# Thinning the semaphore waits of the L1 cross-attention pipeline (K/V load gate, ScalarE splits and evacuations, VectorE rotate, TensorE scores, transposes and weigh_v)

A Trainium2 kernel in raw Bass, reviewed for correctness before it was run.

## The reference

~~~python
import numpy as np
import jax
import jax.numpy as jnp
def _softmax(x, axis=-1):
    return jax.nn.softmax(x, axis=axis)
def _gelu(x):
    return jax.nn.gelu(x, approximate=True)
def _silu(x):
    return jax.nn.silu(x)
def _sigmoid(x):
    return jax.nn.sigmoid(x)
def _layernorm(x, axis=-1, eps=1e-05):
    m = jnp.mean(x, axis=axis, keepdims=True)
    v = jnp.var(x, axis=axis, keepdims=True)
    return (x - m) / jnp.sqrt(v + eps)
def _scatter_add(tgt, idx, src, axis=0):
    return tgt.at[idx].add(src)
def _segment_sum(src, seg, n):
    return jax.ops.segment_sum(src, seg, n)
kernel_name = 'mk_flamingo_gated_d2_seqx_r8_498774'
def setup_inputs(seed: int=0):
    np.random.seed(seed)
    _w = jnp.asarray
    def _rec_inputs():
        import jax
        import jax.numpy as jnp
        _rk = jax.random.key(seed)
        x = 0.0001212 + 1 * jax.random.normal(jax.random.fold_in(_rk, 1), (8, 128, 512), jnp.float32)
        _lenS = 128 - jax.random.randint(jax.random.fold_in(_rk, 7), (8,), 0, max(1, 128 // 4) + 1, jnp.int32)
        _lenS2 = 128 - jax.random.randint(jax.random.fold_in(_rk, 8), (8,), 0, max(1, 128 // 4) + 1, jnp.int32)
        _ctx_4096P = jax.random.normal(jax.random.fold_in(_rk, 11), (8, 16, 512), jnp.float32)
        _ctx_4096c = jax.random.dirichlet(jax.random.fold_in(_rk, 511), 0.3 * jnp.ones((16,), jnp.float32), (8, 128))
        _ctx_4096t = jnp.einsum('bsk,bkd->bsd', _ctx_4096c, _ctx_4096P)
        _ctx_4096t = _ctx_4096t * jax.lax.rsqrt(jnp.mean(jnp.square(_ctx_4096t)) + 1e-12) * 0.953939
        ctx_4096 = -0.000125008 + 0.999885 * (_ctx_4096t + 0.3 * jax.random.normal(jax.random.fold_in(_rk, 611), (8, 128, 512), jnp.float32))
        _validS = jnp.arange(128)[None, :] < _lenS[:, None]
        _validS2 = jnp.arange(128)[None, :] < _lenS2[:, None]
        _causal = jnp.tril(jnp.ones((128, 128), dtype=bool))
        mask_BxSxS2_ff1 = jnp.where(jnp.ones((8, 128, 128), dtype=bool), 1.0, 0.0).astype(jnp.float32)
        _g = jax.random.normal(jax.random.fold_in(_rk, 9001), (2, 2), jnp.float32)
        _g = jnp.sign(_g) * jnp.maximum(jnp.abs(_g), 1.0) + (_g == 0) * 1.0
        g_xattn = _g[0]
        g_ffn = _g[1]
        return (x, ctx_4096, mask_BxSxS2_ff1, g_xattn, g_ffn)
    x, ctx_4096, mask_BxSxS2_ff1, g_xattn, g_ffn = _rec_inputs()
    def _L0_xattn_setup():
        import jax, jax.numpy as jnp
        import numpy as np
        N, C, S = (16, 64, 512)
        rng = jax.random.key(seed)
        k1, k2, k3 = jax.random.split(rng, 3)
        return {'key': jax.random.normal(k1, (N, C, S), dtype=jnp.float32), 'value': jax.random.normal(k2, (N, C, S), dtype=jnp.float32), 'query': jax.random.normal(k3, (N, C, S), dtype=jnp.float32)}
    _L0_xattn_all = _L0_xattn_setup()
    _L0_xattn_in = {k: v for k, v in _L0_xattn_all.items() if k in ()}
    del _L0_xattn_all
    def _L0_ffn_setup():
        import jax, jax.numpy as jnp
        import numpy as np
        BLOCK = 32
        EMAX = 2
        def _quant_elem(x, mbits):
            emin = 0.0
            max_norm = (2.0 - 2.0 ** (-mbits)) * 2.0 ** EMAX
            ax = jnp.abs(x)
            e = jnp.floor(jnp.log2(jnp.maximum(ax, 2.0 ** (-30))))
            e = jnp.maximum(e, emin)
            step = jnp.exp2(e - mbits)
            q = jnp.round(x / step) * step
            return jnp.clip(q, -max_norm, max_norm)
        def _mx_quant(x, mbits):
            s = x.shape
            xb = x.reshape(s[:-1] + (s[-1] // BLOCK, BLOCK))
            amax = jnp.max(jnp.abs(xb), axis=-1, keepdims=True)
            shared_exp = jnp.floor(jnp.log2(jnp.where(amax > 0, amax, 1.0))) - EMAX
            scale = jnp.exp2(shared_exp)
            q = _quant_elem(xb / scale, mbits) * scale
            return q.reshape(s)
        def _mx_linear(x, w):
            xq = _mx_quant(x, 3)
            wq = _mx_quant(w, 1)
            return jnp.matmul(xq, wq.T)
        key = jax.random.key(seed)
        k1, k2, k3, k4 = jax.random.split(key, 4)
        B, L, H, I = (2, 256, 512, 1376)
        return {'x': jax.random.normal(k1, (B, L, H), dtype=jnp.float32), 'w_gate': jax.random.normal(k2, (I, H), dtype=jnp.float32) * 0.02, 'w_up': jax.random.normal(k3, (I, H), dtype=jnp.float32) * 0.02, 'w_down': jax.random.normal(k4, (H, I), dtype=jnp.float32) * 0.02}
    _L0_ffn_all = _L0_ffn_setup()
    _L0_ffn_in = {k: v for k, v in _L0_ffn_all.items() if k in ('w_gate', 'w_up', 'w_down')}
    del _L0_ffn_all
    def _L1_xattn_setup():
        import jax, jax.numpy as jnp
        import numpy as np
        N_Q_HEADS = 32
        N_KV_HEADS = 8
        D_MODEL = 512
        D_K = 128
        D_V = 128
        ROPE_BASE = 10000.0
        def _rope(x):
            d = x.shape[-1]
            s = x.shape[2]
            inv_freq = 1.0 / ROPE_BASE ** (jnp.arange(0, d, 2, dtype=jnp.float32) / d)
            ang = jnp.arange(s, dtype=jnp.float32)[:, None] * inv_freq[None, :]
            cos = jnp.concatenate([jnp.cos(ang), jnp.cos(ang)], axis=-1)[None, None]
            sin = jnp.concatenate([jnp.sin(ang), jnp.sin(ang)], axis=-1)[None, None]
            x1, x2 = (x[..., :d // 2], x[..., d // 2:])
            rot = jnp.concatenate([-x2, x1], axis=-1)
            return x * cos + rot * sin
        key = jax.random.key(seed)
        ks = jax.random.split(key, 8)
        bs, s = (2, 128)
        inp = {'query': jax.random.normal(ks[0], (bs, s, D_MODEL), dtype=jnp.float32), 'key': jax.random.normal(ks[1], (bs, s, D_MODEL), dtype=jnp.float32), 'value': jax.random.normal(ks[2], (bs, s, D_MODEL), dtype=jnp.float32), 'mask': jnp.ones((bs, s, s), dtype=jnp.float32), 'wq': jax.random.normal(ks[3], (D_MODEL, N_Q_HEADS * D_K), dtype=jnp.float32) * 0.02, 'wk': jax.random.normal(ks[4], (D_MODEL, N_KV_HEADS * D_K), dtype=jnp.float32) * 0.02, 'wv': jax.random.normal(ks[5], (D_MODEL, N_KV_HEADS * D_V), dtype=jnp.float32) * 0.02, 'wo': jax.random.normal(ks[6], (N_Q_HEADS * D_V, D_MODEL), dtype=jnp.float32) * 0.02}
        return inp
    _L1_xattn_all = _L1_xattn_setup()
    _L1_xattn_in = {k: v for k, v in _L1_xattn_all.items() if k in ('wq', 'wk', 'wv', 'wo')}
    del _L1_xattn_all
    def _L1_ffn_setup():
        import jax, jax.numpy as jnp
        import numpy as np
        def sparsemax(z):
            E = z.shape[-1]
            z_sorted = -jnp.sort(-z, axis=-1)
            z_cum = jnp.cumsum(z_sorted, axis=-1)
            k = jnp.arange(1, E + 1, dtype=z.dtype)
            support = 1.0 + k * z_sorted > z_cum
            k_z = jnp.sum(support, axis=-1, keepdims=True)
            tau_sum = jnp.take_along_axis(z_cum, k_z.astype(jnp.int32) - 1, axis=-1)
            tau = (tau_sum - 1.0) / k_z.astype(z.dtype)
            return jnp.maximum(z - tau, 0.0)
        key = jax.random.key(seed)
        ks = jax.random.split(key, 6)
        B, S, D_IN, D_OUT, E, R = (8, 256, 512, 512, 8, 16)
        x = jax.random.normal(ks[0], (B, S, D_IN), dtype=jnp.float32)
        W_base = jax.random.normal(ks[1], (D_OUT, D_IN), dtype=jnp.float32) * D_IN ** (-0.5)
        b_base = jax.random.normal(ks[2], (D_OUT,), dtype=jnp.float32) * 0.01
        W_router = jax.random.normal(ks[3], (E, D_IN), dtype=jnp.float32) * D_IN ** (-0.5)
        b_router = jnp.zeros((E,), dtype=jnp.float32)
        lora_A = jax.random.normal(ks[4], (E, D_IN, R), dtype=jnp.float32) * D_IN ** (-0.5)
        lora_B = jnp.zeros((E, R, D_OUT), dtype=jnp.float32)
        return {'x': x, 'W_base': W_base, 'b_base': b_base, 'W_router': W_router, 'b_router': b_router, 'lora_A': lora_A, 'lora_B': lora_B}
    _L1_ffn_all = _L1_ffn_setup()
    _L1_ffn_in = {k: v for k, v in _L1_ffn_all.items() if k in ('W_base', 'b_base', 'W_router', 'b_router', 'lora_A', 'lora_B')}
    del _L1_ffn_all
    return {'x': x, 'ctx_4096': ctx_4096, 'mask_BxSxS2_ff1': mask_BxSxS2_ff1, 'g_xattn': g_xattn, 'g_ffn': g_ffn, 'L0_ffn_w_gate': _L0_ffn_in['w_gate'], 'L0_ffn_w_up': _L0_ffn_in['w_up'], 'L0_ffn_w_down': _L0_ffn_in['w_down'], 'L1_xattn_wq': _L1_xattn_in['wq'], 'L1_xattn_wk': _L1_xattn_in['wk'], 'L1_xattn_wv': _L1_xattn_in['wv'], 'L1_xattn_wo': _L1_xattn_in['wo'], 'L1_ffn_W_base': _L1_ffn_in['W_base'], 'L1_ffn_b_base': _L1_ffn_in['b_base'], 'L1_ffn_W_router': _L1_ffn_in['W_router'], 'L1_ffn_b_router': _L1_ffn_in['b_router'], 'L1_ffn_lora_A': _L1_ffn_in['lora_A'], 'L1_ffn_lora_B': _L1_ffn_in['lora_B']}
def reference(x, ctx_4096, mask_BxSxS2_ff1, g_xattn, g_ffn, L0_ffn_w_gate, L0_ffn_w_up, L0_ffn_w_down, L1_xattn_wq, L1_xattn_wk, L1_xattn_wv, L1_xattn_wo, L1_ffn_W_base, L1_ffn_b_base, L1_ffn_W_router, L1_ffn_b_router, L1_ffn_lora_A, L1_ffn_lora_B):
    import jax
    import jax.numpy as jnp
    def _L0_xattn_ref(key, value, query):
        import jax, jax.numpy as jnp
        import numpy as np
        N, C, S = (16, 64, 512)
        KC = key.shape[1]
        sim = jnp.einsum('ncs,nds->ncd', key, query) * KC ** (-0.5)
        sim = jax.nn.softmax(sim, axis=1)
        context = jnp.einsum('ncd,nds->ncs', sim, value)
        return context
    def _L0_ffn_ref(x, w_gate, w_up, w_down):
        import jax, jax.numpy as jnp
        import numpy as np
        BLOCK = 32
        EMAX = 2
        def _quant_elem(x, mbits):
            emin = 0.0
            max_norm = (2.0 - 2.0 ** (-mbits)) * 2.0 ** EMAX
            ax = jnp.abs(x)
            e = jnp.floor(jnp.log2(jnp.maximum(ax, 2.0 ** (-30))))
            e = jnp.maximum(e, emin)
            step = jnp.exp2(e - mbits)
            q = jnp.round(x / step) * step
            return jnp.clip(q, -max_norm, max_norm)
        def _mx_quant(x, mbits):
            s = x.shape
            xb = x.reshape(s[:-1] + (s[-1] // BLOCK, BLOCK))
            amax = jnp.max(jnp.abs(xb), axis=-1, keepdims=True)
            shared_exp = jnp.floor(jnp.log2(jnp.where(amax > 0, amax, 1.0))) - EMAX
            scale = jnp.exp2(shared_exp)
            q = _quant_elem(xb / scale, mbits) * scale
            return q.reshape(s)
        def _mx_linear(x, w):
            xq = _mx_quant(x, 3)
            wq = _mx_quant(w, 1)
            return jnp.matmul(xq, wq.T)
        gate = _mx_linear(x, w_gate)
        up = _mx_linear(x, w_up)
        inter = jax.nn.silu(gate) * up
        return _mx_linear(inter, w_down)
    def _L1_xattn_ref(query, key, value, mask, wq, wk, wv, wo):
        import jax, jax.numpy as jnp
        import numpy as np
        N_Q_HEADS = 32
        N_KV_HEADS = 8
        D_MODEL = 512
        D_K = 128
        D_V = 128
        ROPE_BASE = 10000.0
        def _rope(x):
            d = x.shape[-1]
            s = x.shape[2]
            inv_freq = 1.0 / ROPE_BASE ** (jnp.arange(0, d, 2, dtype=jnp.float32) / d)
            ang = jnp.arange(s, dtype=jnp.float32)[:, None] * inv_freq[None, :]
            cos = jnp.concatenate([jnp.cos(ang), jnp.cos(ang)], axis=-1)[None, None]
            sin = jnp.concatenate([jnp.sin(ang), jnp.sin(ang)], axis=-1)[None, None]
            x1, x2 = (x[..., :d // 2], x[..., d // 2:])
            rot = jnp.concatenate([-x2, x1], axis=-1)
            return x * cos + rot * sin
        bs, s, _ = query.shape
        g = N_Q_HEADS // N_KV_HEADS
        q = (query @ wq).reshape(bs, s, N_Q_HEADS, D_K).transpose(0, 2, 1, 3)
        k = (key @ wk).reshape(bs, s, N_KV_HEADS, D_K).transpose(0, 2, 1, 3)
        v = (value @ wv).reshape(bs, s, N_KV_HEADS, D_V).transpose(0, 2, 1, 3)
        q = _rope(q)
        k = _rope(k)
        scale = jnp.sqrt(jnp.float32(D_K))
        qg = q.reshape(bs, N_KV_HEADS, g, s, D_K)
        scores = jnp.einsum('bhgqd,bhkd->bhgqk', qg, k) / scale
        masked = jnp.where(mask[:, None, None].astype(bool), scores, -1000000000.0)
        w = jax.nn.softmax(masked, axis=-1)
        out = jnp.einsum('bhgqk,bhkd->bhgqd', w, v)
        out = out.reshape(bs, N_Q_HEADS, s, D_V).transpose(0, 2, 1, 3).reshape(bs, s, N_Q_HEADS * D_V)
        return out @ wo
    def _L1_ffn_ref(x, W_base, b_base, W_router, b_router, lora_A, lora_B):
        import jax, jax.numpy as jnp
        import numpy as np
        def sparsemax(z):
            E = z.shape[-1]
            z_sorted = -jnp.sort(-z, axis=-1)
            z_cum = jnp.cumsum(z_sorted, axis=-1)
            k = jnp.arange(1, E + 1, dtype=z.dtype)
            support = 1.0 + k * z_sorted > z_cum
            k_z = jnp.sum(support, axis=-1, keepdims=True)
            tau_sum = jnp.take_along_axis(z_cum, k_z.astype(jnp.int32) - 1, axis=-1)
            tau = (tau_sum - 1.0) / k_z.astype(z.dtype)
            return jnp.maximum(z - tau, 0.0)
        base_out = jnp.einsum('bsd,od->bso', x, W_base) + b_base
        logits = jnp.einsum('bsd,ed->bse', x, W_router) + b_router
        weights = sparsemax(logits)
        h = jnp.einsum('bsd,edr->bser', x, lora_A)
        expert_out = jnp.einsum('bser,bse,ero->bso', h, weights, lora_B)
        return base_out + expert_out
    x = x + jnp.tanh(g_xattn[0]) * _L0_xattn_ref(ctx_4096, ctx_4096, _layernorm(x, axis=-1))
    x = x + jnp.tanh(g_ffn[0]) * _L0_ffn_ref(_layernorm(x, axis=-1), L0_ffn_w_gate, L0_ffn_w_up, L0_ffn_w_down)
    x = x + jnp.tanh(g_xattn[1]) * _L1_xattn_ref(_layernorm(x, axis=-1), ctx_4096, ctx_4096, mask_BxSxS2_ff1, L1_xattn_wq, L1_xattn_wk, L1_xattn_wv, L1_xattn_wo)
    x = x + jnp.tanh(g_ffn[1]) * _L1_ffn_ref(_layernorm(x, axis=-1), L1_ffn_W_base, L1_ffn_b_base, L1_ffn_W_router, L1_ffn_b_router, L1_ffn_lora_A, L1_ffn_lora_B)
    return x
_drawn_inputs = setup_inputs
def setup_inputs(seed=0):
    import zlib
    import numpy as np
    out = dict(_drawn_inputs(seed))
    spreads = {'g_ffn': (-1.0, 0.2), 'L1_ffn_b_router': (0.0, 0.29), 'L1_ffn_lora_B': (0.0, 0.1)}
    factors = {'L1_xattn_wq': 3.918, 'L1_xattn_wk': 3.899, 'L1_ffn_b_base': 8.0}
    for name, (base, spread) in spreads.items():
        noise = np.random.default_rng([zlib.crc32(name.encode()), seed]).standard_normal(out[name].shape)
        drawn = base * np.exp(spread * noise) if base else spread * noise
        out[name] = jnp.asarray(drawn.astype(out[name].dtype))
    for name, factor in factors.items():
        out[name] = (out[name] * factor).astype(out[name].dtype)
    return out
~~~

## The kernel before

This version passed the check below.

Parts that the change does not touch are left out, as marked.

~~~python
from contextlib import ExitStack
import concourse.bass as bass
from concourse import mybir
from concourse.alu_op_type import AluOpType as ALU
ACT = mybir.ActivationFunctionType
F32 = mybir.dt.float32
F32R = mybir.dt.float32r
BF16 = mybir.dt.bfloat16
FP8 = mybir.dt.float8e4
I32 = mybir.dt.int32
AX_X = mybir.AxisListType.X
P = 128
B = 8
S = 128
T = B * S
D = 512
C = D // P
HQ, G, DH = 32, 8, 128
R = HQ // G
HALF = T // 2
INTER = 1376
IC = -(-INTER // P)
ILAST = INTER - (IC - 1) * P
BLK = 32
E, RANK = 8, 16
EPS = 1e-5
EXP_BITS = 0x7F800000
TINY = 2.0 ** -100
L0_SCALE = float(S) ** -0.5
L1_SCALE = float(DH) ** -0.5
BIG = 1.5e38
def build(nc, x, ctx_in, mask, g_xattn, g_ffn, w_gate, w_up, w_down, wq, wk, wv, wo,
          W_base, b_base, W_router, b_router, lora_A, lora_B, table, out):
    kt_dram = nc.dram_tensor("kt_scratch", (G, DH, T), F32).ap()
    v_dram = nc.dram_tensor("v_scratch", (B, S, G * DH), F32).ap()
    xf = x
    root = ExitStack()
    with root:
        def sem(name):
            return root.enter_context(nc.semaphore(name))
        def alloc(stack, name, shape, dt):
            return stack.enter_context(nc.sbuf_tensor(name, shape, dt))
        def bank(stack, name, shape, dt):
            return stack.enter_context(nc.psum_tensor(name, shape, dt))
# ... lines 45 to 87 left out
        with ExitStack() as mid:
            wguT = alloc(mid, "wguT", [P, 2, C, INTER], BF16)
            wdT = alloc(mid, "wdT", [P, IC, D], BF16)
            with ExitStack() as st:
# ... lines 92 to 105 left out
                WQ = INTER
# ... lines 107 to 110 left out
                NB = INTER // BLK
# ... lines 112 to 132 left out
                NT = IC + C
                STEPS = 16
# ... lines 135 to 144 left out
                def _(sp):
# ... lines 146 to 178 left out
                    for t in range(STEPS):
# ... lines 180 to 183 left out
                        sp.wait_ge(s_krot, t + 1)
                        g, half = 4 * (t // 8) + (t % 8) // 2, t % 2
                        sp.dma_start(kt_dram[g, :, half * HALF:(half + 1) * HALF], k_rot[:, :]).then_inc(s_kst, 16)
                        sp.wait_ge(s_vev, t + 1)
                        sp.dma_start(v_dram[t % 8, :, (t // 8) * 512:(t // 8 + 1) * 512], v_out[:, :]).then_inc(s_vst, 16)
# ... lines 189 to 423 left out
            with ExitStack() as st:
                NBX = D // BLK
                NBI = INTER // BLK
# ... lines 427 to 443 left out
                NTL = [(0, 512), (512, 512), (1024, INTER - 1024)]
# ... lines 445 to 504 left out
                    def x_from_psum(b):
                        act.wait_ge(s_xqT, b + 1)
                        if b:
                            act.wait_ge(s_gu, 3 * b)
                        act.activation(x_qT[:, :, :], bxt.rearrange("p (c s) -> p c s", c=C), ACT.Copy).then_inc(s_xqTc, 1)
                    x_from_psum(0)
                    for s in range(B + 2):
                        if s < B:
                            for i, (o, n) in enumerate(NTL):
                                q = 3 * s + i
                                act.wait_ge(s_gu, q + 1)
                                if q >= 2:
                                    act.wait_ge(s_mul, q - 1)
                                act.activation(sil[:, q % 2, 0:n], gu[q % 2][0][:, 0:n], ACT.Silu).then_inc(s_sil, 1)
                        if 1 <= s <= B:
                            b = s - 1
                            act.wait_ge(s_iqT, b + 1)
                            if b:
                                act.wait_ge(s_dn, b)
                            act.activation(i_qT[:, 0:8, :], bit[0][:, :].rearrange("p (c s) -> p c s", c=8), ACT.Copy)
                            act.activation(i_qT[:, 8:10, :], bit[1][:, 0:256].rearrange("p (c s) -> p c s", c=2), ACT.Copy)
                            act.activation(i_qT[0:ILAST, 10, :], bit[1][0:ILAST, 256:384], ACT.Copy).then_inc(s_iqTc, 1)
                        if s + 1 < B:
                            x_from_psum(s + 1)
                        if s >= 2:
                            b = s - 2
                            act.wait_ge(s_n2T, b + 1)
                            act.activation(xT_hi[:, :, b * P:(b + 1) * P], bn2[:, :].rearrange("p (c s) -> p c s", c=C),
                                           ACT.Copy).then_inc(s_n2hi, 1)
                @blk.tensor
                def _(pe):
                    def transpose_x(b):
                        pe.wait_ge(s_xq, b + 1)
                        for c in range(C):
                            last = pe.transpose(bxt[:, c * P:(c + 1) * P], x_q[:, c * P:(c + 1) * P], ident16[:, :])
                        last.then_inc(s_xqT, 1)
                    transpose_x(0)
                    for s in range(B + 2):
                        if s < B:
                            pe.wait_ge(s_xqTc, s + 1)
                            for i, (o, n) in enumerate(NTL):
                                q = 3 * s + i
                                if q >= 2:
                                    pe.wait_ge(s_mul, q - 1)
                                for j in range(2):
                                    for c in range(C):
                                        last = pe.matmul(gu[q % 2][j][:, 0:n], x_qT[:, c, :], wguT[:, j, c, o:o + n],
                                                         start=(c == 0), stop=(c == C - 1))
                                last.then_inc(s_gu, 1)
                        if 1 <= s <= B:
                            b = s - 1
                            pe.wait_ge(s_iq, b + 1)
                            for i in range(IC):
                                n = ILAST if i == IC - 1 else P
                                last = pe.transpose(bit[i // 8][0:n, (i % 8) * P:(i % 8 + 1) * P],
                                                    i_q[:, i * P:i * P + n], ident16[:, :])
                            last.then_inc(s_iqT, 1)
                            pe.wait_ge(s_iqTc, b + 1)
                            if b:
                                pe.wait_ge(s_res1, b)
                            for i in range(IC):
                                n = ILAST if i == IC - 1 else P
                                last = pe.matmul(bd[:, :], i_qT[0:n, i, :], wdT[0:n, i, :], start=(i == 0), stop=(i == IC - 1))
                            last.then_inc(s_dn, 1)
                        if s + 1 < B:
                            transpose_x(s + 1)
                        if s >= 2:
                            b = s - 2
                            pe.wait_ge(s_n2, b + 1)
                            if b:
                                pe.wait_ge(s_n2lo, b)
                            for c in range(C):
                                last = pe.transpose(bn2[:, c * P:(c + 1) * P], xn2[:, c * P:(c + 1) * P], ident)
                            last.then_inc(s_n2T, 1)
        with ExitStack() as st:
            WIN = 16
            NWIN = G * B // WIN
            kt_sb = alloc(st, "kt_sb", [P, 2, T], F32)
            v_sb = alloc(st, "v_sb", [P, 2, B, DH], F32)
            wq_raw = alloc(st, "wq_raw", [P, 2, C, DH], F32)
            wq_hi = alloc(st, "wq_hi", [P, R, C, DH], F32R)
            wq_lo = alloc(st, "wq_lo", [P, R, C, DH], F32R)
            wo_raw = alloc(st, "wo_raw", [P, 2, D], F32)
            wo_hi = alloc(st, "wo_hi", [P, 2, R, D], F32R)
            wo_lo = alloc(st, "wo_lo", [P, 2, R, D], F32R)
            qT = alloc(st, "qT", [P, 2, R, HALF], F32)
            q_swap = alloc(st, "q_swap", [P, HALF], F32)
            q_t1 = alloc(st, "q_t1", [P, HALF], F32)
            q_t2 = alloc(st, "q_t2", [P, HALF], F32)
            sc_m = alloc(st, "sc_m", [P, R, S], F32)
            pr = alloc(st, "pr", [P, R, S], F32)
            pn = alloc(st, "pn", [P, R, S], F32)
            nmax = alloc(st, "nmax", [P, 2, R], F32)
            rsum = alloc(st, "rsum", [P, R], F32)
            rinv = alloc(st, "rinv", [P, R], F32)
            pT = alloc(st, "pT", [P, R, S], F32)
            oT_hi = alloc(st, "oT_hi", [P, R, S], F32R)
            oT_lo = alloc(st, "oT_lo", [P, R, S], F32R)
            b_s = [bank(st, f"c_s{i}", [P, 512], F32) for i in range(2)]
            b_q = [bank(st, f"c_q{i}", [P, 512], F32) for i in range(2)]
            b_pt = bank(st, "c_pt", [P, 512], F32)
            b_ot = bank(st, "c_ot", [P, 512], F32)
            b_o = [bank(st, f"c_o{i}", [P, 512], F32) for i in range(2)]
            s_kv = [sem("s_kv0"), sem("s_kv1")]
            s_wqraw = [sem("s_wqraw0"), sem("s_wqraw1")]
            s_woraw = [sem("s_woraw0"), sem("s_woraw1")]
            s_wqhi, s_wqlo, s_wohi, s_wolo = (sem(n) for n in ("s_wqhi", "s_wqlo", "s_wohi", "s_wolo"))
            s_qmm, s_qswap, s_qt1, s_qt2, s_qrot = (sem(n) for n in ("s_qmm", "s_qswap", "s_qt1", "s_qt2", "s_qrot"))
            s_sc, s_msk, s_mx0, s_mx, s_ex, s_ri, s_nrm = (sem(n) for n in ("s_sc", "s_msk", "s_mx0", "s_mx", "s_ex", "s_ri", "s_nrm"))
            s_pT, s_pTc, s_oT, s_ohi, s_olo, s_o, s_acc = (sem(n) for n in ("s_pT", "s_pTc", "s_oT", "s_ohi", "s_olo", "s_o", "s_acc"))
            blk = st.enter_context(nc.Block())
            @blk.sync
            def _(sp):
                def load_wq(slot, g, h):
                    sp.dma_start(wq_raw[:, slot, :, :],
                                 wq[:, bass.ds((g * R + h) * DH, DH)].rearrange("(c p) n -> p c n", p=P))\
                      .then_inc(s_wqraw[slot], 16)
                def load_wo(slot, g, h):
                    sp.dma_start(wo_raw[:, slot, :], wo[bass.ds((g * R + h) * DH, DH), :]).then_inc(s_woraw[slot], 16)
                def load_kv(par, g):
                    sp.dma_start(kt_sb[:, par, :], kt_dram[bass.ds(g, 1), :, :].rearrange("a p t -> p (a t)")).then_inc(s_kv[par], 16)
                    sp.dma_start(v_sb[:, par, :, :], v_dram[:, :, bass.ds(g * DH, DH)].rearrange("b p d -> p b d"))\
                      .then_inc(s_kv[par], 16)
                def weights_of(g, w0):
                    for h0 in (0, 2):
                        for h in (h0, h0 + 1):
                            sp.wait_ge(s_wqlo, w0 + h - 1)
                            load_wq(h % 2, g, h)
                        for h in (h0, h0 + 1):
                            sp.wait_ge(s_wolo, w0 + h - 1)
                            load_wo(h % 2, g, h)
                load_wq(0, 0, 0)
                load_wq(1, 0, 1)
                load_kv(0, 0)
                load_wo(0, 0, 0)
                load_wo(1, 0, 1)
                for h in (2, 3):
                    sp.wait_ge(s_wqlo, h - 1)
                    load_wq(h % 2, 0, h)
                for h in (2, 3):
                    sp.wait_ge(s_wolo, h - 1)
                    load_wo(h % 2, 0, h)
                def window(k, last):
                    for j in range(1 if last else 2):
                        g = 2 * k + 1 + j
                        if j:
                            sp.wait_ge(s_o, 16 * k + 8)
                        else:
                            sp.wait_ge(s_o, 16 * k)
                        load_kv((1 + j) % 2, g)
                        weights_of(g, 8 * k + 4 * (1 + j))
                with sp.Fori(0, NWIN - 1) as k:
                    window(k, False)
                window(NWIN - 1, True)
            @blk.gpsimd
            def _(pool):
                def sin_part(u):
                    pool.wait_ge(s_qswap, u + 1)
                    pool.wait_ge(s_qrot, u)
                    pool.tensor_tensor(q_t2[:, :].rearrange("p (b s) -> p b s", s=S),
                                       q_swap[:, :].rearrange("p (b s) -> p b s", s=S),
                                       sin_t.unsqueeze(1).broadcast_to([P, B // 2, S]), ALU.mult).then_inc(s_qt2, 1)
                def normalise(n):
                    pool.wait_ge(s_ri, n + 1)
                    pool.wait_ge(s_pT, n)
                    pool.tensor_tensor(pn[:, :, :], pr[:, :, :], rinv[:, :].unsqueeze(2).broadcast_to([P, R, S]),
                                       ALU.mult).then_inc(s_nrm, 1)
                for u in range(4):
                    sin_part(u)
                normalise(0)
                sin_part(4)
                def window(k, last):
                    for j in range(1, WIN + 1):
                        n = WIN * k + j
                        if not (last and j == WIN):
                            normalise(n)
                        if not (last and j + 4 >= WIN):
                            sin_part(n + 4)
                with pool.Fori(0, NWIN - 1) as k:
                    window(k, False)
                window(NWIN - 1, True)
            @blk.scalar
            def _(act):
                def wq_split(w, h):
                    act.wait_ge(s_wqraw[h % 2], 8 * w + 16 - 8 * (h % 2))
                    act.activation(wq_hi[:, h, :, :], wq_raw[:, h % 2, :, :], ACT.Copy).then_inc(s_wqhi, 1)
                def wo_split(w, h, par):
                    act.wait_ge(s_woraw[h % 2], 8 * w + 16 - 8 * (h % 2))
                    act.activation(wo_hi[:, par, h, :], wo_raw[:, h % 2, :], ACT.Copy).then_inc(s_wohi, 1)
                def swap(u, par):
                    act.wait_ge(s_qmm, u + 1)
                    act.wait_ge(s_qt2, u)
                    act.activation(q_swap[0:64, :], b_q[par][64:128, :], ACT.Copy)
                    act.activation(q_swap[64:128, :], b_q[par][0:64, :], ACT.Copy).then_inc(s_qswap, 1)
                def exps(n):
                    act.wait_ge(s_mx, n + 1)
                    act.wait_ge(s_nrm, n)
                    for h in range(R):
                        last = act.activation(pr[:, h, :], sc_m[:, h, :], ACT.Exp, bias=nmax[:, 1, h:h + 1], scale=L1_SCALE,
                                              accum_out=rsum[:, h:h + 1])
                    last.then_inc(s_ex, 1)
                def back(m):
                    act.wait_ge(s_pT, m + 1)
                    act.wait_ge(s_oT, m)
                    act.activation(pT[:, :, :], b_pt[:, :].rearrange("p (h s) -> p h s", h=R), ACT.Copy).then_inc(s_pTc, 1)
                def out_hi(m):
                    act.wait_ge(s_oT, m + 1)
                    act.wait_ge(s_o, m)
                    act.activation(oT_hi[:, :, :], b_ot[:, :].rearrange("p (h s) -> p h s", h=R), ACT.Copy).then_inc(s_ohi, 1)
                for h in range(R):
                    wq_split(h, h)
                for h in range(R):
                    wo_split(h, h, 0)
                for u in range(4):
                    swap(u, u % 2)
                exps(0)
                swap(4, 0)
                def window(k, last):
                    for j in range(1, WIN + 1):
                        n = WIN * k + j
                        b = j % 8
                        w = 8 * k + 4 * (j // 8 + 1)
                        final = last and j >= 8
                        if 1 <= b <= 4 and not final:
                            act.wait_ge(s_qmm, 8 * (2 * k + j // 8) + 4 + b)
                            wq_split(w + b - 1, b - 1)
                        if b >= 4 and not final:
                            act.wait_ge(s_o, WIN * k + 8 * (j // 8))
                            wo_split(w + b - 4, b - 4, (j // 8 + 1) % 2)
                        back(n - 1)
                        if not (last and j == WIN):
                            exps(n)
                        out_hi(n - 1)
                        if not (last and j + 4 >= WIN):
                            swap(n + 4, j % 2)
                with act.Fori(0, NWIN - 1) as k:
                    window(k, False)
                window(NWIN - 1, True)
            @blk.vector
            def _(dve):
                def wq_split(w, h):
                    dve.wait_ge(s_wqhi, w + 1)
                    dve.tensor_tensor(wq_lo[:, h, :, :], wq_raw[:, h % 2, :, :], wq_hi[:, h, :, :].bitcast(F32),
                                      ALU.subtract).then_inc(s_wqlo, 1)
                def wo_split(w, h, par):
                    dve.wait_ge(s_wohi, w + 1)
                    dve.tensor_tensor(wo_lo[:, par, h, :], wo_raw[:, h % 2, :], wo_hi[:, par, h, :].bitcast(F32),
                                      ALU.subtract).then_inc(s_wolo, 1)
                def cos_part(u, par):
                    dve.wait_ge(s_qswap, u + 1)
                    dve.wait_ge(s_qrot, u)
                    dve.tensor_tensor(q_t1[:, :].rearrange("p (b s) -> p b s", s=S),
                                      b_q[par][:, :].rearrange("p (b s) -> p b s", s=S),
                                      cos_t.unsqueeze(1).broadcast_to([P, B // 2, S]), ALU.mult).then_inc(s_qt1, 1)
                def rotate(u, half, h, reads):
                    dve.wait_ge(s_qt1, u + 1)
                    dve.wait_ge(s_qt2, u + 1)
                    dve.wait_ge(s_sc, reads)
                    dve.tensor_tensor(qT[:, half, h, :], q_t1[:, :], q_t2[:, :], ALU.add).then_inc(s_qrot, 1)
                def mask_and_max(n, par, b):
                    dve.wait_ge(s_sc, n + 1)
                    dve.wait_ge(s_ex, n)
                    dve.tensor_tensor(sc_m[:, :, :], b_s[par][:, :].rearrange("p (h s) -> p h s", h=R),
                                      mask_lim[:, b, :].unsqueeze(1).broadcast_to([P, R, S]), ALU.min).then_inc(s_msk, 1)
                    dve.wait_ge(s_msk, n + 1)
                    dve.tensor_reduce(nmax[:, 0, :], sc_m[:, :, :], AX_X, ALU.max).then_inc(s_mx0, 1)
                    dve.wait_ge(s_mx0, n + 1)
                    dve.tensor_scalar(nmax[:, 1, :], nmax[:, 0, :], -L1_SCALE, None, ALU.mult).then_inc(s_mx, 1)
                def recip(n):
                    dve.wait_ge(s_ex, n + 1)
                    dve.wait_ge(s_nrm, n)
                    dve.reciprocal(rinv[:, :], rsum[:, :]).then_inc(s_ri, 1)
                def out_lo(m):
                    dve.wait_ge(s_ohi, m + 1)
                    dve.tensor_tensor(oT_lo[:, :, :], b_ot[:, :].rearrange("p (h s) -> p h s", h=R),
                                      oT_hi[:, :, :].bitcast(F32), ALU.subtract).then_inc(s_olo, 1)
                def residual(m, par, b):
                    dve.wait_ge(s_o, m + 1)
                    dve.scalar_tensor_tensor(x_res[:, b, :], b_o[par][:, :], tg[:, 1:2], x_res[:, b, :],
                                             ALU.mult, ALU.add).then_inc(s_acc, 1)
                dve.drain().then_inc(s_acc, 2)
                for h in range(R):
                    wq_split(h, h)
                for h in range(R):
                    wo_split(h, h, 0)
                for u in range(4):
                    cos_part(u, u % 2)
                    rotate(u, 0, u, 0)
                mask_and_max(0, 0, 0)
                recip(0)
                cos_part(4, 0)
                rotate(4, 1, 0, 0)
                def window(k, last):
                    for j in range(1, WIN + 1):
                        n = WIN * k + j
                        b = j % 8
                        w = 8 * k + 4 * (j // 8 + 1)
                        final = last and j >= 8
                        if 1 <= b <= 4 and not final:
                            wq_split(w + b - 1, b - 1)
                        if b >= 4 and not final:
                            wo_split(w + b - 4, b - 4, (j // 8 + 1) % 2)
                        if not (last and j == WIN):
                            mask_and_max(n, j % 2, b)
                        out_lo(n - 1)
                        if not (last and j == WIN):
                            recip(n)
                        if not (last and j + 4 >= WIN):
                            u8 = (j + 4) % 8
                            cos_part(n + 4, j % 2)
                            rotate(n + 4, u8 // 4, u8 % 4, n - u8 % 4)
                        residual(n - 1, (j - 1) % 2, (j - 1) % 8)
                with dve.Fori(0, NWIN - 1) as k:
                    window(k, False)
                window(NWIN - 1, True)
            @blk.tensor
            def _(pe):
                def scores(n, par, b, g2, q_ready, kv_ready):
                    pe.wait_ge(s_qrot, q_ready)
                    pe.wait_ge(s_kv[g2], kv_ready)
                    if not isinstance(n, int) or n >= 2:
                        pe.wait_ge(s_msk, n - 1)
                    for h in range(R):
                        last = pe.matmul(b_s[par][:, h * S:(h + 1) * S], qT[:, b // 4, h, (b % 4) * S:(b % 4 + 1) * S],
                                         kt_sb[:, g2, b * S:(b + 1) * S], start=True, stop=True)
                    last.then_inc(s_sc, 1)
                def queries(u, par, half, h, w, part):
                    if part == 0:
                        pe.wait_ge(s_wqlo, w)
                        if not isinstance(u, int) or u >= 2:
                            pe.wait_ge(s_qt1, u - 1)
                    toks = slice(half * HALF, (half + 1) * HALF)
                    for c in ((0, 1), (2, 3))[part]:
                        last = product3(pe, b_q[par][:, :], (wq_hi[:, h, c, :], wq_lo[:, h, c, :]),
                                        (xT_hi[:, c, toks], xT_lo[:, c, toks]), c == 0, c == C - 1)
                    if part == 1:
                        last.then_inc(s_qmm, 1)
                def transposes(m):
                    pe.wait_ge(s_nrm, m + 1)
                    pe.wait_ge(s_pTc, m)
                    for h in range(R):
                        last = pe.transpose(b_pt[:, h * S:(h + 1) * S], pn[:, h, :], ident)
                    last.then_inc(s_pT, 1)
                def weigh_v(m, g2, b):
                    pe.wait_ge(s_pTc, m + 1)
                    pe.wait_ge(s_olo, m)
                    pe.matmul(b_ot[:, :], v_sb[:, g2, b, :], pT[:, :, :], start=True, stop=True).then_inc(s_oT, 1)
                def project(m, par, g2, w):
                    pe.wait_ge(s_olo, m + 1)
                    pe.wait_ge(s_wolo, w)
                    pe.wait_ge(s_acc, m + 1)
                    for h in range(R):
                        last = product3(pe, b_o[par][:, :], (oT_hi[:, h, :], oT_lo[:, h, :]),
                                        (wo_hi[:, g2, h, :], wo_lo[:, g2, h, :]), h == 0, h == R - 1)
                    last.then_inc(s_o, 1)
                for u in range(4):
                    queries(u, u % 2, 0, u, u + 1, 0)
                    queries(u, u % 2, 0, u, u + 1, 1)
                scores(0, 0, 0, 0, 4, 32)
                queries(4, 0, 1, 0, 4, 0)
                queries(4, 0, 1, 0, 4, 1)
                def window(k, last):
                    for j in range(1, WIN + 1):
                        n = WIN * k + j
                        m = n - 1
                        b, g2 = j % 8, (j // 8) % 2
                        gp, bp = ((j - 1) // 8) % 2, (j - 1) % 8
                        if not (last and j == WIN):
                            scores(n, j % 2, b, g2, 16 * k + 8 * (j // 8) + 4 * (b // 4) + 4,
                                   32 * (k + (2 if j == WIN else 1)))
                        transposes(m)
                        unit = not (last and j + 4 >= WIN)
                        u8 = (j + 4) % 8
                        args = (n + 4, j % 2, u8 // 4, u8 % 4, 8 * k + 4 * ((j + 4) // 8) + u8 % 4 + 1)
                        if unit:
                            queries(*args, 0)
                        weigh_v(m, gp, bp)
                        if unit:
                            queries(*args, 1)
                        project(m, (j - 1) % 2, gp, 8 * k + 4 * ((j - 1) // 8) + 4)
                with pe.Fori(0, NWIN - 1) as k:
                    window(k, False)
                window(NWIN - 1, True)
        with ExitStack() as st:
            ER = E * RANK
            NRT = E + ER
            wb_raw = alloc(st, "wb_raw", [P, C, D], F32)
            wb_hi = alloc(st, "wb_hi", [P, C, D], F32R)
            wb_lo = alloc(st, "wb_lo", [P, C, D], F32R)
            wr_raw = alloc(st, "wr_raw", [E, D], F32)
            ra = alloc(st, "ra", [P, C, NRT], F32)
            ra_hi = alloc(st, "ra_hi", [P, C, NRT], F32R)
            ra_lo = alloc(st, "ra_lo", [P, C, NRT], F32R)
            lb = alloc(st, "lb", [P, D], F32)
            bias_b = alloc(st, "bias_b", [P, D], F32)
            bias_r = alloc(st, "bias_r", [P, E], F32)
            kvec = alloc(st, "kvec", [P, E], F32)
            one8 = alloc(st, "one8", [P, E], F32)
            lg = alloc(st, "lg", [P, NRT], F32)
            z = alloc(st, "z", [P, 8, E], F32)
            sc1 = alloc(st, "sc1", [P, 4], F32)
            hw = alloc(st, "hw", [P, E, RANK], F32)
            hwT = alloc(st, "hwT", [P, P], F32)
            tmp = alloc(st, "tmp", [P, D], F32)
            y = alloc(st, "y", [P, 2, D], F32)
            b_w = bank(st, "d_w", [P, 512], F32)
            b_x = bank(st, "d_x", [P, 512], F32)
            b_r = bank(st, "d_r", [P, 512], F32)
            b_h = bank(st, "d_h", [P, 512], F32)
            b_y = [bank(st, f"d_y{i}", [P, 512], F32) for i in range(2)]
            s_dw, s_dr, s_da, s_db, s_dbias = (sem(n) for n in ("s_dw", "s_dr", "s_da", "s_db", "s_dbias"))
            s_wbT, s_wbhi, s_wblo, s_rT, s_rTc, s_rahi, s_ralo = (sem(n) for n in ("s_wbT", "s_wbhi", "s_wblo", "s_rT", "s_rTc", "s_rahi", "s_ralo"))
            s_n3, s_n3T, s_n3hi, s_n3lo = (sem(n) for n in ("s_n3", "s_n3T", "s_n3hi", "s_n3lo"))
            s_lg, s_hw, s_hT, s_hTc, s_y, s_yo = (sem(n) for n in ("s_lg", "s_hw", "s_hT", "s_hTc", "s_y", "s_yo"))
            s_out = [sem("s_out0"), sem("s_out1")]
            s_kv8 = sem("s_kv8")
            blk = st.enter_context(nc.Block())
            @blk.sync
            def _(sp):
                sp.dma_start(wb_raw[:, :, :], W_base.rearrange("(o p) n -> p o n", p=P)).then_inc(s_dw, 16)
                sp.dma_start(wr_raw[:, :], W_router).then_inc(s_dr, 16)
                for e in range(E):
                    sp.dma_start(ra[:, :, E + e * RANK:E + (e + 1) * RANK],
                                 lora_A[e].rearrange("(c p) r -> p c r", p=P)).then_inc(s_da, 16)
                sp.dma_start(lb[:, :], lora_B.rearrange("e r o -> (e r) o")).then_inc(s_db, 16)
                sp.dma_start(bias_b[:, :], b_base.rearrange("(a n) -> a n", a=1).broadcast_to([P, D])).then_inc(s_dbias, 16)
                sp.dma_start(bias_r[:, :], b_router.rearrange("(a n) -> a n", a=1).broadcast_to([P, E])).then_inc(s_dbias, 16)
                for b in range(B):
                    sp.wait_ge(s_yo, b + 1)
                    sp.dma_start(out[b], y[:, b % 2, :]).then_inc(s_out[b % 2], 16)
                for o in s_out:
                    sp.wait_ge(o, 16 * B // 2)
            @blk.gpsimd
            def _(pool):
                pool.memset(one8[:, :], 1.0)
                for e in range(E):
                    last = pool.memset(kvec[:, e:e + 1], float(e + 1))
                last.then_inc(s_kv8, 1)
                for _i in range(B):
                    power(pool)
            @blk.tensor
            def _(pe):
                pe.wait_ge(s_dr, 16)
                for c in range(C):
                    last = pe.transpose(b_r[:, c * E:(c + 1) * E], wr_raw[:, c * P:(c + 1) * P], ident[0:E, 0:E])
                last.then_inc(s_rT, 1)
                pe.wait_ge(s_dw, 16)
                for c in range(C):
                    if c:
                        pe.wait_ge(s_wblo, c)
                    for o in range(C):
                        last = pe.transpose(b_w[:, o * P:(o + 1) * P], wb_raw[:, o, c * P:(c + 1) * P], ident)
                    last.then_inc(s_wbT, 1)
                for s in range(B + 1):
                    if s < B:
                        pe.wait_ge(s_n3, s + 1)
                        if s:
                            pe.wait_ge(s_n3lo, s)
                        for c in range(C):
                            last = pe.transpose(b_x[:, c * P:(c + 1) * P], xn[:, c * P:(c + 1) * P], ident)
                        last.then_inc(s_n3T, 1)
                        pe.wait_ge(s_n3lo, s + 1)
                        pe.wait_ge(s_ralo, 1)
                        if s:
                            pe.wait_ge(s_hw, s)
                        else:
                            pe.wait_ge(s_rTc, 1)
                        toks = slice(s * P, (s + 1) * P)
                        for c in range(C):
                            last = product3(pe, b_r[:, 0:NRT], (xT_hi[:, c, toks], xT_lo[:, c, toks]),
                                            (ra_hi[:, c, :], ra_lo[:, c, :]), c == 0, c == C - 1)
                        last.then_inc(s_lg, 1)
                    if s < B:
                        pe.wait_ge(s_wblo, C)
                        if s >= 2:
                            pe.wait_ge(s_yo, s - 1)
                        for c in range(C):
                            product3(pe, b_y[s % 2][:, :], (xT_hi[:, c, toks], xT_lo[:, c, toks]),
                                     (wb_hi[:, c, :], wb_lo[:, c, :]), c == 0, False)
                    if s >= 1:
                        b = s - 1
                        pe.wait_ge(s_hw, b + 1)
                        if b:
                            pe.wait_ge(s_hTc, b)
                        pe.transpose(b_h[:, 0:P], hw[:, :, :], ident).then_inc(s_hT, 1)
                        pe.wait_ge(s_hTc, b + 1)
                        pe.wait_ge(s_db, 16)
                        pe.matmul(b_y[b % 2][:, :], hwT[:, :], lb[:, :], start=False, stop=True).then_inc(s_y, 1)
            @blk.scalar
            def _(act):
                act.wait_ge(s_rT, 1)
                act.activation(ra[:, :, 0:E], b_r[:, 0:C * E].rearrange("p (c e) -> p c e", c=C), ACT.Copy).then_inc(s_rTc, 1)
                act.wait_ge(s_rTc, 1)
                act.wait_ge(s_da, 16 * E)
# ... lines 999 to 1057 left out
_INS = ['x', 'ctx_4096', 'mask_BxSxS2_ff1', 'g_xattn', 'g_ffn', 'L0_ffn_w_gate', 'L0_ffn_w_up', 'L0_ffn_w_down',
# ... lines 1059 to 1066 left out
def kernel(**inputs):
# ... lines 1068 to 1077 left out
    for key, a in arrays.items():
        args.append(nc.dram_tensor(key, a.shape, _mybir.dt.from_np(a.dtype), kind="ExternalInput").ap())
    args.append(nc.dram_tensor("out_0_dram", (B, S, D), F32, kind="ExternalOutput").ap())
# ... lines 1081 to 1084 left out
~~~

## The change

The L1 attention stage runs 64 (group, batch) units through five engines, with a semaphore wait in front of almost every reuse of a buffer. This version drops waits whose condition an earlier wait of the same engine, or in-order completion on TensorE, already implies. It also moves the SP gate for the odd-parity K/V load to `16 * k + 1`, so the load starts once the first unit of the new window has been projected. The data flow and arithmetic stay the same, with fewer sequencer instructions per unit.

~~~diff
--- before.py
+++ after.py
@@ -649,9 +649,9 @@
                         g = 2 * k + 1 + j
                         if j:
                             sp.wait_ge(s_o, 16 * k + 8)
                         else:
-                            sp.wait_ge(s_o, 16 * k)
+                            sp.wait_ge(s_o, 16 * k + 1)
                         load_kv((1 + j) % 2, g)
                         weights_of(g, 8 * k + 4 * (1 + j))
                 with sp.Fori(0, NWIN - 1) as k:
                     window(k, False)
@@ -704,13 +704,11 @@
                                               accum_out=rsum[:, h:h + 1])
                     last.then_inc(s_ex, 1)
                 def back(m):
                     act.wait_ge(s_pT, m + 1)
-                    act.wait_ge(s_oT, m)
                     act.activation(pT[:, :, :], b_pt[:, :].rearrange("p (h s) -> p h s", h=R), ACT.Copy).then_inc(s_pTc, 1)
                 def out_hi(m):
                     act.wait_ge(s_oT, m + 1)
-                    act.wait_ge(s_o, m)
                     act.activation(oT_hi[:, :, :], b_ot[:, :].rearrange("p (h s) -> p h s", h=R), ACT.Copy).then_inc(s_ohi, 1)
                 for h in range(R):
                     wq_split(h, h)
                 for h in range(R):
@@ -728,9 +726,8 @@
                         if 1 <= b <= 4 and not final:
                             act.wait_ge(s_qmm, 8 * (2 * k + j // 8) + 4 + b)
                             wq_split(w + b - 1, b - 1)
                         if b >= 4 and not final:
-                            act.wait_ge(s_o, WIN * k + 8 * (j // 8))
                             wo_split(w + b - 4, b - 4, (j // 8 + 1) % 2)
                         back(n - 1)
                         if not (last and j == WIN):
                             exps(n)
@@ -755,12 +752,11 @@
                     dve.wait_ge(s_qrot, u)
                     dve.tensor_tensor(q_t1[:, :].rearrange("p (b s) -> p b s", s=S),
                                       b_q[par][:, :].rearrange("p (b s) -> p b s", s=S),
                                       cos_t.unsqueeze(1).broadcast_to([P, B // 2, S]), ALU.mult).then_inc(s_qt1, 1)
-                def rotate(u, half, h, reads):
+                def rotate(u, half, h):
                     dve.wait_ge(s_qt1, u + 1)
                     dve.wait_ge(s_qt2, u + 1)
-                    dve.wait_ge(s_sc, reads)
                     dve.tensor_tensor(qT[:, half, h, :], q_t1[:, :], q_t2[:, :], ALU.add).then_inc(s_qrot, 1)
                 def mask_and_max(n, par, b):
                     dve.wait_ge(s_sc, n + 1)
                     dve.wait_ge(s_ex, n)
@@ -788,13 +784,13 @@
                 for h in range(R):
                     wo_split(h, h, 0)
                 for u in range(4):
                     cos_part(u, u % 2)
-                    rotate(u, 0, u, 0)
+                    rotate(u, 0, u)
                 mask_and_max(0, 0, 0)
                 recip(0)
                 cos_part(4, 0)
-                rotate(4, 1, 0, 0)
+                rotate(4, 1, 0)
                 def window(k, last):
                     for j in range(1, WIN + 1):
                         n = WIN * k + j
                         b = j % 8
@@ -811,9 +807,9 @@
                             recip(n)
                         if not (last and j + 4 >= WIN):
                             u8 = (j + 4) % 8
                             cos_part(n + 4, j % 2)
-                            rotate(n + 4, u8 // 4, u8 % 4, n - u8 % 4)
+                            rotate(n + 4, u8 // 4, u8 % 4)
                         residual(n - 1, (j - 1) % 2, (j - 1) % 8)
                 with dve.Fori(0, NWIN - 1) as k:
                     window(k, False)
                 window(NWIN - 1, True)
@@ -821,10 +817,8 @@
             def _(pe):
                 def scores(n, par, b, g2, q_ready, kv_ready):
                     pe.wait_ge(s_qrot, q_ready)
                     pe.wait_ge(s_kv[g2], kv_ready)
-                    if not isinstance(n, int) or n >= 2:
-                        pe.wait_ge(s_msk, n - 1)
                     for h in range(R):
                         last = pe.matmul(b_s[par][:, h * S:(h + 1) * S], qT[:, b // 4, h, (b % 4) * S:(b % 4 + 1) * S],
                                          kt_sb[:, g2, b * S:(b + 1) * S], start=True, stop=True)
                     last.then_inc(s_sc, 1)
@@ -840,15 +834,13 @@
                     if part == 1:
                         last.then_inc(s_qmm, 1)
                 def transposes(m):
                     pe.wait_ge(s_nrm, m + 1)
-                    pe.wait_ge(s_pTc, m)
                     for h in range(R):
                         last = pe.transpose(b_pt[:, h * S:(h + 1) * S], pn[:, h, :], ident)
                     last.then_inc(s_pT, 1)
                 def weigh_v(m, g2, b):
                     pe.wait_ge(s_pTc, m + 1)
-                    pe.wait_ge(s_olo, m)
                     pe.matmul(b_ot[:, :], v_sb[:, g2, b, :], pT[:, :, :], start=True, stop=True).then_inc(s_oT, 1)
                 def project(m, par, g2, w):
                     pe.wait_ge(s_olo, m + 1)
                     pe.wait_ge(s_wolo, w)
~~~

## The check

The check is the build for the chip, then a run in the instruction-level simulator with its race detector on. The run must end, and the outputs must be finite and agree with the reference within bounds. The ways it can end:

A. it passes
B. a data race: two accesses to the same memory (SBUF, PSUM or DRAM) that nothing orders, a PSUM bank conflict among them
C. a semaphore race: a wait that different increments can meet, or an increment or clear that is not ordered with a wait and can change what the wait sees
D. deadlock or hang: instructions wait on each other for ever, whether the build finds the cycle, the simulator stops, or the run times out
E. NaN or inf turns up in an output or on the way
F. wrong values: finite, but they differ from the reference by more than the check allows
G. a read of memory that was never written or still holds another tile's data, or an access out of bounds
H. the build refuses the kernel: no space, an operand or instruction that the hardware rules do not allow, or a check of the builder such as low-precision accumulation
I. the chip stops the program with an error

## The review, before the run

The removed waits come first, each checked for an order that survives. Unit n runs at step n = 16k + j, with m = n - 1.

- `back(m)` lost `s_oT >= m`, which guarded `pT` against `weigh_v(m-1)`. `out_hi(m-1)`, one step earlier on ScalarE, still waits `s_oT >= m`. Safe.
- `out_hi(m)` lost `s_o >= m`, which guarded `oT_hi` against `project(m-1)`. It still waits `s_oT >= m+1`, and `weigh_v(m)` follows `project(m-1)` on TensorE. The Trainium skill (TensorE: Matmul & The Clock Gate) says matmuls start and end in program order, and the kernel already relies on this with `last.then_inc`. Safe.
- `wo_split` on ScalarE lost `s_o >= WIN*k + 8*(j//8)`, which guarded `wo_hi[par]` against the last projection of the group before. At step n with b >= 4, `out_hi(n-2)` has already waited `s_oT >= n-1`, so `project(n-3)` is done. That is past the last reader, unit n-b-1. VectorE's `wo_lo` write follows through `s_wohi`. Safe.
- `rotate(n+4)` lost `s_sc >= n - u8%4`. `mask_and_max(n)`, earlier in the same VectorE step, waits `s_sc >= n+1`. Safe.
- `scores(n)` lost `s_msk >= n-1`, which guarded `b_s[par]`. `transposes(n-2)` in the step before waits `s_nrm >= n-1`. That follows `recip(n-2)`, `exps(n-2)` and `mask_and_max(n-2)`. Safe, bank conflict included.
- `transposes(m)` lost `s_pTc >= m`. `weigh_v(m-1)` already waited for it. Safe.
- `weigh_v(m)` lost `s_olo >= m`. `project(m-1)` already waited for it, and `out_lo` follows `out_hi` through `s_ohi`. Safe.

Shapes, dtypes, banks and numerics do not change.

The one wait that became stronger is SP's `sp.wait_ge(s_o, 16 * k + 1)`. The old value 16k was already enough to protect `kt_sb[1]` and `v_sb[1]`. Their last readers are units 16k-8 to 16k-1, and `project(16k-1)` raises `s_o` to 16k. The new value has to be checked for progress, because SP issues `weights_of` behind this gate.

With k = 0:

1. SP finishes its prologue loads and waits `s_o >= 1`. The loads of `weights_of(1, 4)` come after that wait.
2. `s_wqraw[0]` has had two loads so far, heads 0 and 2 of group 0, so it stands at 32.
3. ScalarE at j = 1 has b = 1 and w = 4. It passes `s_qmm >= 5`, since the prologue runs `queries` 0 to 4, and enters `wq_split(4, 0)`. There `act.wait_ge(s_wqraw[h % 2], 8 * w + 16 - 8 * (h % 2))` asks for 48. Only `load_wq(0, 1, 0)` can supply that, and SP has not issued it.
4. `back(0)`, `exps(1)` and `out_hi(0)` come after `wq_split` in the same ScalarE step, so none of them runs.
5. TensorE runs `scores(1)`, `transposes(0)` and the first part of `queries(5)`. It then stops in `weigh_v(0)` at `s_pTc >= 1`, which `back(0)` must raise.
6. `project(0)` is the first instruction to raise `s_o`. It sits behind `weigh_v(0)` and also needs `s_olo >= 1`, hence `out_hi(0)`.

The ring is SP on `s_o`, `s_o` on ScalarE's `back(0)` and `out_hi(0)`, ScalarE on `s_wqraw[0]`, and `s_wqraw[0]` on SP. VectorE joins it at `wq_split(4, 0)` with `s_wqhi >= 5`, and GpSimd at `normalise(1)`. Nothing else increments `s_o`, and the `s_acc` head start of 2 from the drain does not touch it. With 16k the first gate was 0 and passed at once. The even gate, `16 * k + 8`, is met by `project(16k+7)` at step j = 8. The next `wq_split` comes only at j = 9, so that gate is sound.

The place that deserves the least trust is the SP gate together with the ScalarE order of `wq_split` before `back` and `out_hi`. No reordering within an engine can break the ring, since each queue blocks at its wait. The removed waits produce no race before this point.

A 2%, B 2%, C 1%, D 93%, E 0.5%, F 0.5%, G 0.5%, H 0.3%, I 0.2%.

Forecast: D

## The result

The version deadlocked.

~~~text
DeadlockException: Deadlock detected!
simulate(): machine quiescent with 23 timeline(s) still parked — deadlock:
  core 0 I-3502: parked on SemWait { wait: SyncWait { sync_type: semaphore, id: 193, ant_name: Some("s_ri"), wait_mode: sem_ge_reg, wait_value: None, wait_reg: Some("Pool_tmp_3498") }, receive_overhead_ns: 8 }
  core 0 I-3781: parked on SemWait { wait: SyncWait { sync_type: semaphore, id: 175, ant_name: Some("s_wqraw0"), wait_mode: sem_ge_reg, wait_value: None, wait_reg: Some("Activation_tmp_3778") }, receive_overhead_ns: 8 }
  core 0 I-4436: parked on SemWait { wait: SyncWait { sync_type: semaphore, id: 179, ant_name: Some("s_wqhi"), wait_mode: sem_ge_reg, wait_value: None, wait_reg: Some("DVE_tmp_4433") }, receive_overhead_ns: 7 }
  core 0 I-5258: parked on DeviceAcquire { device: Engine { engine: PE, component: WAIT_STAGE }, role: OTHER, parts: DeviceParts { mask: 65535, mode: 0 } }
  core 0 I-5258: parked on SemWait { wait: SyncWait { sync_type: semaphore, id: 196, ant_name: Some("s_pTc"), wait_mode: sem_ge_reg, wait_value: None, wait_reg: Some("PE_tmp_5238") }, receive_overhead_ns: 29 }
  core 0 I-5259: parked on DeviceAcquire { device: Engine { engine: PE, component: WAIT_STAGE }, role: OTHER, parts: DeviceParts { mask: 65535, mode: 0 } }
  core 0 I-5260: parked on DeviceAcquire { device: Engine { engine: PE, component: WAIT_STAGE }, role: OTHER, parts: DeviceParts { mask: 65535, mode: 0 } }
  core 0 I-5261: parked on DeviceAcquire { device: Engine { engine: PE, component: WAIT_STAGE }, role: OTHER, parts: DeviceParts { mask: 65535, mode: 0 } }
  core 0 I-5262: parked on DeviceAcquire { device: Engine { engine: PE, component: WAIT_STAGE }, role: OTHER, parts: DeviceParts { mask: 65535, mode: 0 } }
  core 0 I-5263: parked on DeviceAcquire { device: Engine { engine: PE, component: WAIT_STAGE }, role: OTHER, parts: DeviceParts { mask: 65535, mode: 0 } }
  core 0 I-5264: parked on DeviceAcquire { device: Engine { engine: PE, component: WAIT_STAGE }, role: OTHER, parts: DeviceParts { mask: 65535, mode: 0 } }
  core 0 I-5267: parked on DeviceAcquire { device: Engine { engine: PE, component: WAIT_STAGE }, role: OTHER, parts: DeviceParts { mask: 65535, mode: 0 } }
  core 0 I-7397: parked on SemWait { wait: SyncWait { sync_type: semaphore, id: 200, ant_name: Some("s_o"), wait_mode: sem_ge_reg, wait_value: None, wait_reg: Some("SP_tmp_3288") }, receive_overhead_ns: 0 }
  core 0 I-7421: parked on DeviceAcquire { device: Engine { engine: Activation, component: WAIT_STAGE }, role: OTHER, parts: DeviceParts { mask: 65535, mode: 0 } }
[cut]
~~~

## The repair

A later version passed the same check. Against the failing version:

~~~diff
--- before.py
+++ after.py
@@ -619,46 +619,43 @@
                     sp.dma_start(wq_raw[:, slot, :, :],
                                  wq[:, bass.ds((g * R + h) * DH, DH)].rearrange("(c p) n -> p c n", p=P))\
                       .then_inc(s_wqraw[slot], 16)
                 def load_wo(slot, g, h):
                     sp.dma_start(wo_raw[:, slot, :], wo[bass.ds((g * R + h) * DH, DH), :]).then_inc(s_woraw[slot], 16)
                 def load_kv(par, g):
                     sp.dma_start(kt_sb[:, par, :], kt_dram[bass.ds(g, 1), :, :].rearrange("a p t -> p (a t)")).then_inc(s_kv[par], 16)
                     sp.dma_start(v_sb[:, par, :, :], v_dram[:, :, bass.ds(g * DH, DH)].rearrange("b p d -> p b d"))\
                       .then_inc(s_kv[par], 16)
-                def weights_of(g, w0):
-                    for h0 in (0, 2):
-                        for h in (h0, h0 + 1):
-                            sp.wait_ge(s_wqlo, w0 + h - 1)
-                            load_wq(h % 2, g, h)
-                        for h in (h0, h0 + 1):
-                            sp.wait_ge(s_wolo, w0 + h - 1)
-                            load_wo(h % 2, g, h)
+                def weights_of(g, w0, h0):
+                    for h in (h0, h0 + 1):
+                        sp.wait_ge(s_wqlo, w0 + h - 1)
+                        load_wq(h % 2, g, h)
+                    for h in (h0, h0 + 1):
+                        sp.wait_ge(s_wolo, w0 + h - 1)
+                        load_wo(h % 2, g, h)
                 load_wq(0, 0, 0)
                 load_wq(1, 0, 1)
                 load_kv(0, 0)
                 load_wo(0, 0, 0)
                 load_wo(1, 0, 1)
                 for h in (2, 3):
                     sp.wait_ge(s_wqlo, h - 1)
                     load_wq(h % 2, 0, h)
                 for h in (2, 3):
                     sp.wait_ge(s_wolo, h - 1)
                     load_wo(h % 2, 0, h)
                 def window(k, last):
                     for j in range(1 if last else 2):
                         g = 2 * k + 1 + j
-                        if j:
-                            sp.wait_ge(s_o, 16 * k + 8)
-                        else:
-                            sp.wait_ge(s_o, 16 * k + 1)
+                        weights_of(g, 8 * k + 4 * (1 + j), 0)
+                        sp.wait_ge(s_o, 16 * k + 8 * j + 1)
                         load_kv((1 + j) % 2, g)
-                        weights_of(g, 8 * k + 4 * (1 + j))
+                        weights_of(g, 8 * k + 4 * (1 + j), 2)
                 with sp.Fori(0, NWIN - 1) as k:
                     window(k, False)
                 window(NWIN - 1, True)
             @blk.gpsimd
             def _(pool):
                 def sin_part(u):
                     pool.wait_ge(s_qswap, u + 1)
                     pool.wait_ge(s_qrot, u)
                     pool.tensor_tensor(q_t2[:, :].rearrange("p (b s) -> p b s", s=S),
~~~

## Why

The fault is the SP gate `sp.wait_ge(s_o, 16 * k + 1)`, taken together with what stands behind it. In SP's `window`, the gate comes first, then `load_kv`, then `weights_of(g, 8 * k + 4 * (1 + j))`. No weight of group g can be fetched until the gate opens.

**Code order in the first window, k = 0**

- **SP:** the gate asks `s_o >= 1`. `load_wq(0, 1, 0)`, inside `weights_of(1, 4)`, comes after it.
- **ScalarE, j = 1:** `wq_split(4, 0)` comes first, then `back(0)`, `exps(1)`, `out_hi(0)`. The split waits `8 * w + 16 - 8 * (h % 2)` = 48 on `s_wqraw[0]`. SP has issued two loads into slot 0, heads 0 and 2 of group 0, so the semaphore stands at 32.
- **TensorE, j = 1:** `scores(1)`, `transposes(0)` and half of `queries(5)`, whose waits the prologue meets. `weigh_v(0)` follows with `pe.wait_ge(s_pTc, m + 1)`, then `project(0)`, the first instruction that raises `s_o`.

So SP waits for `project(0)`, which stands behind `weigh_v(0)`. `weigh_v(0)` waits for ScalarE's `back(0)`, which stands behind `wq_split(4, 0)`. That split waits for a load standing behind SP's gate.

VectorE is caught in it too: it stops at `wq_split(4, 0)`, which asks `s_wqhi >= 5` and stands ahead of the `out_lo(0)` that `project(0)` also needs. GpSimd hangs off the ring at `normalise(1)`, which asks `s_ri >= 2`.

The message agrees engine by engine:

- SP is parked on `s_o`, Activation on `s_wqraw0` and DVE on `s_wqhi`.
- PE is parked on `s_pTc`, which only `weigh_v` still waits for on TensorE.
- Pool is parked on `s_ri`.

The printed waits take their values from registers and show `wait_value: None`. The trip therefore comes from the count: no `project` can precede the first gate, so the ring closes at k = 0, j = 1.

With `16 * k` the first gate asked for 0 and passed at once. Later trips of this gate were met by `project(16k-1)`, at the step before the new window's first `wq_split`.

**The repair**

The line that removes the fault is `weights_of(g, 8 * k + 4 * (1 + j), 0)`, placed ahead of the gate. For k = 0 its waits are `s_wqlo >= 3` and `4`, then `s_wolo >= 3` and `4`, all met by the prologue splits. Slot 0 reaches 48, ScalarE passes to `back(0)` and `out_hi(0)`, and `project(0)` raises `s_o` to 1.

Heads 2 and 3 stay behind the gate. The first of them is needed at j = 3, after `project(0)` has become possible. This cures the ring, since the dependency itself is gone.

The `h0` parameter of `weights_of` serves this split. The merged gate `16 * k + 8 * j + 1` keeps the value that failed and raises the even gate from `16 * k + 8` to `16 * k + 9`. The early loads make that safe too: slot 0 holds 80 before the gate, which is what `wq_split(8, 0)` asks at j = 9.

The waits dropped on ScalarE, VectorE and TensorE are not restored and had nothing to do with the deadlock. The passing run still lacks them.

A smaller repair would put `16 * k` back and leave the rest (not run). `s_o >= 16k` already covers the last readers of `kt_sb[1]` and `v_sb[1]`.

The evidence does not settle whether that smaller repair passes, or what the rest of the cut list of 23 timelines holds.

## On a chip

A chip would hang as well: the ring consists of semaphore waits in the engines' own in-order programs, and nothing in the simulator's model is needed to close it. The Trainium skill (Debugging Trainium Hangs) lists an unsatisfiable set of semaphore waits as a cause of kernel hangs, and says that an execute which outlives its timeout returns `NRT_TIMEOUT` or status 1204. This rests on that page and the code; no chip run is shown.

## The review in hindsight

The review was right, in letter and in cause. The deciding step was to treat the one strengthened wait as a question of progress after its safety was settled: "The new value has to be checked for progress, because SP issues `weights_of` behind this gate."

It then put numbers on both ends, 32 present against 48 asked on `s_wqraw[0]`. It also used the order of `wq_split` before `back` and `out_hi` inside one ScalarE step.

Its predicted parking places match the message: SP on `s_o`, ScalarE on `s_wqraw0`, VectorE on `s_wqhi`, TensorE on `s_pTc`, and GpSimd at `normalise(1)`, whose first wait is the `s_ri` of the message. Its finding that the dropped waits were covered is supported by the repaired version, which passes without them.

It judged the even gate `16 * k + 8` sound in the failing version, and the count bears that out. No real flaw shows.

## What to carry to other kernels

When a wait's threshold rises, even by one, find the instruction that raises the semaphore to the new value and list what must run before it. Then list what stands behind the wait on its own engine; if the two lists share a load, the wait can never be met. Try the first trip first, where the old value may have been 0 and never blocked. A gate meant for one buffer also delays every unrelated load queued after it, so issue the loads that its release depends on ahead of it, each still behind the wait that guards its own buffer.
